# Rescheduling of next-batch preparation in the fused attention and mixture-of-experts kernel: key refresh by halves, router moved ahead, gates moved to the preceding batch, side work shifted to later steps

A Trainium2 kernel in raw Bass, reviewed for correctness before it was run.

## The reference

~~~python
import numpy as np
import jax
import jax.numpy as jnp
def _softmax(x, axis=-1):
    return jax.nn.softmax(x, axis=axis)
def _gelu(x):
    return jax.nn.gelu(x, approximate=True)
def _silu(x):
    return jax.nn.silu(x)
def _sigmoid(x):
    return jax.nn.sigmoid(x)
def _layernorm(x, axis=-1, eps=1e-05):
    m = jnp.mean(x, axis=axis, keepdims=True)
    v = jnp.var(x, axis=axis, keepdims=True)
    return (x - m) / jnp.sqrt(v + eps)
def _scatter_add(tgt, idx, src, axis=0):
    return tgt.at[idx].add(src)
def _segment_sum(src, seg, n):
    return jax.ops.segment_sum(src, seg, n)
kernel_name = 'mk_prb_d1_jaxref_r8_934f95'
def setup_inputs(seed: int=0):
    np.random.seed(seed)
    _w = jnp.asarray
    def _L0_attn_setup():
        import jax, jax.numpy as jnp
        import numpy as np
        D_MODEL, H, DK, DV = (128, 16, 64, 64)
        key = jax.random.key(seed)
        ks = jax.random.split(key, 9)
        s = lambda fan_in: 1.0 / np.sqrt(fan_in)
        return {'x': jax.random.normal(ks[0], (2, 256, D_MODEL), dtype=jnp.float32), 'Wq': jax.random.uniform(ks[1], (D_MODEL, H * DK), jnp.float32, -s(D_MODEL), s(D_MODEL)), 'bq': jax.random.uniform(ks[2], (H * DK,), jnp.float32, -s(D_MODEL), s(D_MODEL)), 'Wk': jax.random.uniform(ks[3], (D_MODEL, DK), jnp.float32, -s(D_MODEL), s(D_MODEL)), 'bk': jax.random.uniform(ks[4], (DK,), jnp.float32, -s(D_MODEL), s(D_MODEL)), 'Wv': jax.random.uniform(ks[5], (D_MODEL, DV), jnp.float32, -s(D_MODEL), s(D_MODEL)), 'bv': jax.random.uniform(ks[6], (DV,), jnp.float32, -s(D_MODEL), s(D_MODEL)), 'Wo': jax.random.uniform(ks[7], (H * DV, D_MODEL), jnp.float32, -s(H * DV), s(H * DV)), 'bo': jax.random.uniform(ks[8], (D_MODEL,), jnp.float32, -s(H * DV), s(H * DV))}
    _L0_attn_in = _L0_attn_setup()
    def _L0_ffn_setup():
        import jax, jax.numpy as jnp
        import numpy as np
        TOP_K = 2
        EPS = 1e-10
        key = jax.random.key(seed)
        k1, k2, k3, k4 = jax.random.split(key, 4)
        B, S, H, E = (4, 256, 128, 8)
        tokens = jax.random.normal(k1, (B, S, H), dtype=jnp.float32)
        router_w = jax.random.normal(k2, (E, H), dtype=jnp.float32) * (1.0 / np.sqrt(H))
        router_b = jax.random.normal(k3, (E,), dtype=jnp.float32) * 0.01
        expert_weights = jax.random.normal(k4, (E, H, H), dtype=jnp.float32) * (1.0 / np.sqrt(H))
        return {'tokens': tokens, 'router_w': router_w, 'router_b': router_b, 'expert_weights': expert_weights}
    _L0_ffn_in = _L0_ffn_setup()
    _d = {'L0_attn_x': _L0_attn_in['x'], 'L0_attn_Wq': _L0_attn_in['Wq'], 'L0_attn_bq': _L0_attn_in['bq'], 'L0_attn_Wk': _L0_attn_in['Wk'], 'L0_attn_bk': _L0_attn_in['bk'], 'L0_attn_Wv': _L0_attn_in['Wv'], 'L0_attn_bv': _L0_attn_in['bv'], 'L0_attn_Wo': _L0_attn_in['Wo'], 'L0_attn_bo': _L0_attn_in['bo'], 'L0_ffn_router_w': _L0_ffn_in['router_w'], 'L0_ffn_router_b': _L0_ffn_in['router_b'], 'L0_ffn_expert_weights': _L0_ffn_in['expert_weights']}
    _x0 = _d['L0_attn_x']
    _d['L0_attn_x'] = jax.random.normal(jax.random.fold_in(jax.random.key(seed), 1), (8, 512, 128), dtype=_x0.dtype)
    del _x0
    return _d
def reference(L0_attn_x, L0_attn_Wq, L0_attn_bq, L0_attn_Wk, L0_attn_bk, L0_attn_Wv, L0_attn_bv, L0_attn_Wo, L0_attn_bo, L0_ffn_router_w, L0_ffn_router_b, L0_ffn_expert_weights):
    def _L0_attn_ref(x, Wq, bq, Wk, bk, Wv, bv, Wo, bo):
        import jax, jax.numpy as jnp
        import numpy as np
        D_MODEL, H, DK, DV = (128, 16, 64, 64)
        B, S, _ = x.shape
        q = (x @ Wq + bq).reshape(B, S, H, DK)
        k = x @ Wk + bk
        v = x @ Wv + bv
        scores = jnp.einsum('bshd,btd->bhst', q, k) / np.sqrt(DK).astype(x.dtype)
        w = jax.nn.softmax(scores, axis=-1)
        out = jnp.einsum('bhst,btd->bshd', w, v).reshape(B, S, H * DV)
        return out @ Wo + bo
    def _L0_ffn_ref(tokens, router_w, router_b, expert_weights):
        import jax, jax.numpy as jnp
        import numpy as np
        TOP_K = 2
        EPS = 1e-10
        B, S, H = tokens.shape
        E = expert_weights.shape[0]
        logits = jnp.einsum('bsh,eh->bse', tokens, router_w) + router_b
        probs = jax.nn.softmax(logits, axis=-1)
        top_p, top_i = jax.lax.top_k(probs, TOP_K)
        w = top_p / (jnp.sum(top_p, axis=-1, keepdims=True) + EPS)
        x = tokens.reshape(-1, H)
        idx = top_i.reshape(-1, TOP_K)
        wf = w.reshape(-1, TOP_K)
        y_all = jnp.einsum('nh,ehd->ned', x, expert_weights)
        y_k = jnp.take_along_axis(y_all, idx[:, :, None], axis=1)
        out = jnp.einsum('nk,nkh->nh', wf, y_k)
        acc = jnp.clip(jnp.sum(wf, axis=-1), EPS, None)
        out = (out / acc[:, None]).reshape(B, S, H)
        scale = 1.0 + jnp.sum(w, axis=-1, keepdims=True) * EPS
        return out * scale
    x = L0_attn_x
    xn = _layernorm(x, axis=-1)
    x = x + _L0_attn_ref(xn, L0_attn_Wq, L0_attn_bq, L0_attn_Wk, L0_attn_bk, L0_attn_Wv, L0_attn_bv, L0_attn_Wo, L0_attn_bo) + _L0_ffn_ref(xn, L0_ffn_router_w, L0_ffn_router_b, L0_ffn_expert_weights)
    return x
_drawn_inputs = setup_inputs
def setup_inputs(seed=0):
    import zlib
    import numpy as np
    out = dict(_drawn_inputs(seed))
    spreads = {}
    factors = {'L0_attn_Wq': 6.265,
     'L0_attn_bq': 8.0,
     'L0_attn_Wk': 6.35,
     'L0_attn_bk': 64.0,
     'L0_attn_Wv': 3.809,
     'L0_attn_bo': 3.744,
     'L0_attn_bv': 2.719}
    for name, (base, spread) in spreads.items():
        noise = np.random.default_rng([zlib.crc32(name.encode()), seed]).standard_normal(out[name].shape)
        drawn = base * np.exp(spread * noise) if base else spread * noise
        out[name] = jnp.asarray(drawn.astype(out[name].dtype))
    for name, factor in factors.items():
        out[name] = (out[name] * factor).astype(out[name].dtype)
    return out
~~~

## The kernel before

This version passed the check below.

Parts that the change does not touch are left out, as marked.

~~~python
from contextlib import ExitStack
import concourse.bass as bass
from concourse import mybir
F32 = mybir.dt.float32
F32R = mybir.dt.float32r
F16 = mybir.dt.float16
I32 = mybir.dt.int32
ALU = mybir.AluOpType
ACT = mybir.ActivationFunctionType
AX = mybir.AxisListType
P = 128
B, S, D = 8, 512, 128
H, DK = 16, 64
EXPERTS = 8
T = S // P
PAIRS = H // 2
UNITS = B * H
HALF = EXPERTS // 2
VW = 2 * DK + 1
VS = VW + 1
LN_EPS = 1e-5
MOE_EPS = 1e-10
RSQRT_MAGIC = 0x5F3759DF
SIDE_PAIR = 4
NEWTON = 4
EXP_TOP = 8.0
LN_EXP_TOP = 2.0794415416798357
VALUE_TOP = 1024.0
SCALE = float(DK) ** -0.5
LN_STEPS = 2 + 1 + 2 + 3 * NEWTON
GATE_STEPS = 29
# ... lines 32 to 36 left out
WCOLS = WE0 + EXPERTS * D
# ... lines 38 to 40 left out
CCOLS = RANK0 + EXPERTS
def live(b, h, ahead):
    return not isinstance(b, int) or 0 <= H * b + h + ahead < UNITS
def build(nc, x, weights, wo, columns, out):
    ctx = ExitStack()
    with ctx:
        def sb(name, shape, dt):
            return ctx.enter_context(nc.sbuf_tensor(name, shape, dt))
        def ps(name, shape, dt=F32):
            return ctx.enter_context(nc.psum_tensor(name, shape, dt))
        def sem(name):
            return ctx.enter_context(nc.semaphore(name))
# ... lines 53 to 144 left out
        def _(sp):
            sp.dma_start(x_sb[:, 0:T * D].rearrange("p (t d) -> p t d", t=T),
                         x[0].rearrange("(t p) d -> p t d", p=P)).then_inc(x_in[0], 16)
            sp.dma_start(cols[:, :], columns).then_inc(cols_in, 16)
            sp.dma_start(w_raw[:, 0:WE0], weights[:, 0:WE0]).then_inc(w_in, 16)
            sp.dma_start(w_raw[:, WE0:], weights[:, WE0:]).then_inc(experts_in, 16)
            for i in range(1, B):
                sp.dma_start(x_sb[:, i * T * D:(i + 1) * T * D].rearrange("p (t d) -> p t d", t=T),
                             x[i].rearrange("(t p) d -> p t d", p=P)).then_inc(x_in[1] if i == 1 else x_rest_in, 16)
            sp.dma_start(wo_sb[:, :], wo).then_inc(wo_in, 16)
            def value(v):
# ... lines 156 to 192 left out
        def _(pool):
# ... lines 194 to 206 left out
            def add_parts(u, h, bank):
                pool.wait_ge(o_parts_set, u * 2 + (bank + 1))
                tiles = slice(2 * bank, 2 * bank + 2)
                head = slice((h % 2) * DK, (h % 2) * DK + DK)
                nc.gpsimd.tensor_tensor(o_pair[:, (h // 2) % 2, tiles, head], o_parts[:, h % 2, tiles, 0:DK],
                                        o_parts[:, h % 2, tiles, DK:2 * DK], ALU.add).then_inc(o_pair_set, 1)
# ... lines 213 to 223 left out
                    slot(b, h)
            over_batches(pool, body)
            for h in range(H, H + 3):
                slot(B - 1, h)
        @block.scalar
        def _(act):
            act.wait_ge(w_in, 16)
            nc.scalar.activation(w_hi[:, 0:WE0], w_raw[:, 0:WE0], ACT.Copy).then_inc(w_hi_set, 1)
            def xt_high(b):
                act.wait_ge(xt_up, b + 1)
                nc.scalar.activation(xt_hi[:, :], side_ps[:, :], ACT.Copy).then_inc(xt_hi_set, 1)
            def k_high(b):
                act.wait_ge(k_up, b + 1)
                nc.scalar.activation(k_hi_next[:, :], side_ps[:, :], ACT.Identity,
                                     bias=cols[:, BK0:BK0 + 1]).then_inc(k_hi_next_set, 1)
            def k_current(b):
                if live(b, 0, -H):
                    act.wait_ge(scores_up, b * (H * T))
                act.wait_ge(k_hi_next_set, b + 1)
                nc.scalar.activation(k_hi[:, :], k_hi_next[:, :].bitcast(F32), ACT.Copy).then_inc(k_hi_set, 1)
            def v_transposed(b):
                act.wait_ge(v_up, b + 1)
                nc.scalar.activation(v_t[:, :], side_ps[:, :], ACT.Identity,
                                     bias=cols[:, BV0:BV0 + 1]).then_inc(v_t_set, 1)
            def v_high(b):
                act.wait_ge(vt_up, b + 1)
                nc.scalar.activation(v_next[:, :].rearrange("p (t c) -> p t c", t=T)[:, :, DK:2 * DK],
                                     side_ps[:, :].rearrange("p (t c) -> p t c", t=T)[:, :, 0:DK],
                                     ACT.Copy).then_inc(v_hi_set, 1)
            def v_unit_current(b):
                if live(b, 0, -H):
                    act.wait_ge(ot_set, b * PAIRS)
                act.wait_ge(v_scaled_set, b + 1)
                nc.scalar.activation(v_unit[:, :], v_unit_next[:, :], ACT.Copy).then_inc(v_unit_set, 1)
            def exp_logits(b):
                act.wait_ge(shifted_set, b + 1)
                nc.scalar.activation(probs[:, 0, :, :], logits[:, 1, :, :], ACT.Exp).then_inc(exp_logits_set, 1)
            def q_high(j, p):
                act.wait_ge(q_up, j + 1)
                for dst in (q_even, q_odd):
                    nc.scalar.activation(dst[:, p % 4, :], q_bank(p)[:, :], ACT.Identity,
                                         bias=cols[:, BQ0 + p % PAIRS:BQ0 + p % PAIRS + 1]).then_inc(q_hi_set, 1)
            def exponentials(u, h, tt):
                act.wait_ge(scores_up, u * T + (tt + 1))
                nc.scalar.activation(e_hi[:, h % 4, tt, :], score_ps[:, tt % 2, :], ACT.Exp,
                                     scale=SCALE)
                if not (isinstance(u, int) and u == 0):
                    act.wait_ge(e_lo_set, u * T + (tt - T + 1))
                nc.scalar.activation(e_full[:, tt, :], score_ps[:, tt % 2, :], ACT.Exp,
                                     scale=SCALE).then_inc(exp_set, 1)
            def out_transposed(j, p, b):
                act.wait_ge(ot_up, j + 1)
                if p == 0:
                    act.wait_ge(v_unit_set, b + 1)
                nc.scalar.activation(o_t[:, p % PAIRS, :], work_ps[:, :], ACT.Copy,
                                     scale=v_unit[:, 0:1]).then_inc(ot_set, 1)
            def attention_out(b):
                act.wait_ge(wo_up, b + 1)
                nc.scalar.activation(attn_t[:, :], work_ps[:, :], ACT.Identity,
                                     bias=cols[:, BO0:BO0 + 1]).then_inc(attn_set, 1)
            act.wait_ge(cols_in, 16)
            act.wait_ge(consts_set, 6)
            xt_high(0)
            k_high(0)
            q_high(0, 0)
            v_transposed(0)
            q_high(1, 1)
            v_high(0)
            q_high(2, 2)
            act.wait_ge(experts_in, 16)
            nc.scalar.activation(w_hi[:, WE0:], w_raw[:, WE0:], ACT.Copy).then_inc(w_hi_set, 1)
            exp_logits(0)
            def slot(b, h):
                u = b * H + h
                if h == 0:
                    k_current(b)
                for tt in range(T):
                    if live(b, h, 0):
                        exponentials(u, h, tt)
                    if tt == 0 and h == 3 and live(b, h, 0):
                        v_unit_current(b)
                    if tt == 1:
                        if h == 10 and live(b, h, H):
                            xt_high(b + 1)
                        if h == 11 and live(b, h, H):
                            k_high(b + 1)
                        if h == 12 and live(b, h, H):
                            v_transposed(b + 1)
                        if h == 13 and live(b, h, H):
                            v_high(b + 1)
                    if tt == 3:
                        if h == 3 and live(b, h, -H):
                            attention_out(b - 1)
                        if h == 14 and live(b, h, H):
                            exp_logits(b + 1)
                    if tt == 2 + (h == 3) and h % 2 == 1 and live(b, h, 5):
                        q_high(b * PAIRS + (h + 1) // 2 + 2, (h + 1) // 2 + 2)
                    if tt == 2 and h % 2 == 0 and live(b, h, -4):
                        out_transposed(b * PAIRS + (h - 4) // 2, (h - 4) // 2, b)
            def body(b):
                for h in range(H):
                    slot(b, h)
            over_batches(act, body)
            for h in range(H, H + 3):
                slot(B - 1, h)
            attention_out(B - 1)
        @block.tensor
        def _(pe):
            work, side = [None], [None]
            def take(bank, next_reader, value):
                if bank[0] is not None:
                    pe.wait_ge(*bank[0])
                bank[0] = (next_reader, value)
            def product(dst, stationary, moving, sem_):
# ... lines 338 to 340 left out
                last = nc.tensor.matmul(dst, s_lo, m_hi, start=False, stop=True)
                if sem_ is not None:
                    last.then_inc(sem_, 1)
            def weight(a, n):
# ... lines 345 to 347 left out
            def transpose_xn(b):
                take(side, xt_lo_set, b + 1)
                pe.wait_ge(xn_set, b + 1)
                for t in range(T):
                    last = nc.tensor.transpose(side_ps[:, t * P:(t + 1) * P], xn[:, t, :], ident[:, :])
                last.then_inc(xt_up, 1)
            def project_k(b):
                take(side, k_lo_next_set, b + 1)
                pe.wait_ge(xt_hi_set, b + 1)
                pe.wait_ge(xt_lo_set, b + 1)
                product(side_ps[:, :], weight(KK0, 2 * DK), tokens(0, S), k_up)
            def project_v(b):
                take(side, v_t_set, b + 1)
                product(side_ps[:, :], weight(VV0, 2 * DK), tokens(0, S), v_up)
            def transpose_v(b):
                take(side, v_next_set, b + 1)
                pe.wait_ge(v_scaled_set, b + 1)
                for t in range(T):
                    last = nc.tensor.transpose(side_ps[:, t * P:(t + 1) * P], v_scaled[:, t * P:(t + 1) * P],
                                               ident[:, :])
                last.then_inc(vt_up, 1)
            def route(b):
                take(side, logits_set, b + 1)
                for t in range(T):
                    product(side_ps[:, t * EXPERTS:(t + 1) * EXPERTS], tokens(t * P, P), weight(RT0, EXPERTS),
                            router_up if t == T - 1 else None)
            def project_q(j, p, b_next):
                take(side if q_bank(p) is side_ps else work, q_lo_set, j + 1)
                if p == PAIRS:
                    pe.wait_ge(xt_hi_set, b_next + 1)
                    pe.wait_ge(xt_lo_set, b_next + 1)
                product(q_bank(p)[:, :], weight(WQ0 + (p % PAIRS) * P, P), tokens(0, S), q_up)
            def experts(b, item):
                t, half = item // 2, item % 2
                if isinstance(b, int) and b == 0 and item == 0:
                    pe.wait_ge(w_hi_set, 2)
                    pe.wait_ge(w_lo_set, 2)
                take(side, experts_step, (b * (2 * T) + (item + 1)) * HALF)
                product(side_ps[:, :], tokens(t * P, P), weight(WE0 + half * S, S), experts_up)
            def maxima(u, h, st):
                j2 = (h // 2) % 2
                if st == 0:
                    pe.wait_ge(q_full_in[j2], q_full_value(u, h))
                if not (isinstance(u, int) and u * T + st < 2):
                    pe.wait_ge(max_set, u * T + (st - 1))
                q = q_full_even if h % 2 == 0 else q_full_odd
                k = k_hi_next if h % H < 2 else k_hi
                nc.tensor.matmul(max_ps[:, st % 2, :], q[:, (h // 2) % 4, st * P:(st + 1) * P], k[:, :],
                                 start=True, stop=True).then_inc(max_up, 1)
            def q_full_value(u, h):
                if isinstance(u, int):
                    return 64 * (u // 4 + 1)
                return (u - h % 4) * 16 + 64
            def shift_row(u, h):
                take(side, shift_row_set, u + 1)
                pe.wait_ge(max_set, u * T + T)
                nc.tensor.transpose(side_ps[0:T, 0:P], neg_max[:, h % 4, :], ident[:, :]).then_inc(shift_up, 1)
            def scores(u, h, tt):
                if tt == 0:
                    pe.wait_ge(shift_in[h % 2], (u - h % 2) * 8 + 16)
                if not (isinstance(u, int) and u * T + tt < 2):
                    pe.wait_ge(exp_set, u * T + (tt - 1))
                n, keys = (h // 2) % 4, slice(tt * P, (tt + 1) * P)
                full, high, low = ((q_full_even, q_even, k_lo_even) if h % 2 == 0 else (q_full_odd, q_odd, k_lo_odd))
                nc.tensor.matmul(score_ps[:, tt % 2, :], k_hi[:, keys], full[:, n, :], start=True, stop=False)
                nc.tensor.matmul(score_ps[:, tt % 2, :], low[:, keys], high[:, n, :],
                                 start=False, stop=True).then_inc(scores_up, 1)
            def weighted_values(u, h, st):
                bank = st // 2
                if st == 0:
                    pe.wait_ge(e_lo_set, u * T + T)
                if st % 2 == 0 and not (isinstance(u, int) and u == 0):
                    pe.wait_ge(o_parts_set, u * 2 + (bank - 1))
                a = (st % 2) * VS
                for tt in range(T):
# ... lines 423 to 429 left out
            def transpose_out(j, p):
                take(work, ot_set, j + 1)
                pe.wait_ge(o_pair_set, j * 4 + 4)
                for t in range(T):
                    last = nc.tensor.transpose(work_ps[:, t * P:(t + 1) * P], o_pair[:, p % 2, t, :], ident[:, :])
                last.then_inc(ot_up, 1)
            def project_out(b, pairs):
                if pairs[0] == 0:
                    take(work, attn_set, b + 1)
                    pe.wait_ge(ot_set, (b + 1) * PAIRS)
                    pe.wait_ge(wo_in, 16)
                for p in pairs:
                    last = nc.tensor.matmul(work_ps[:, :], wo_sb[:, p * D:(p + 1) * D], o_t[:, p, :],
                                            start=(p == 0), stop=(p == PAIRS - 1))
                if p == PAIRS - 1:
                    last.then_inc(wo_up, 1)
            def transpose_final(b):
                take(work, final_set, b + 1)
                pe.wait_ge(attn_set, b + 1)
                for t in range(T):
                    last = nc.tensor.transpose(work_ps[:, t * P:(t + 1) * P], attn_t[:, t * P:(t + 1) * P],
                                               ident[:, :])
                last.then_inc(final_up, 1)
            pe.wait_ge(ident_set, 1)
            transpose_xn(0)
            pe.wait_ge(w_hi_set, 1)
            pe.wait_ge(w_lo_set, 1)
            project_k(0)
            project_q(0, 0, 0)
            project_v(0)
            project_q(1, 1, 0)
            transpose_v(0)
            project_q(2, 2, 0)
            route(0)
            pe.wait_ge(k_hi_next_set, 1)
            for u in (0, 1):
                for st in range(T):
                    maxima(u, u, st)
            shift_row(0, 0)
            def slot(b, h):
                u = b * H + h
                if h == 0:
                    if live(b, h, -2):
                        weighted_values(u - 2, h - 2, 0)
                    pe.wait_ge(k_hi_set, b + 1)
                    pe.wait_ge(k_lo_set, b + 1)
                if h == 2 and live(b, h, 0):
                    pe.wait_ge(v_cur_set, b + 1)
                if h == 14 and live(b, h, 2):
                    pe.wait_ge(k_hi_next_set, b + 2)
                for tt in range(T):
                    if live(b, h, 0):
                        scores(u, h, tt)
                    if live(b, h, -2) and not (h == 0 and tt == 0):
                        weighted_values(u - 2, h - 2, tt)
                    if tt == 0 and live(b, h, 1):
                        shift_row(u + 1, h + 1)
                    if live(b, h, 2):
                        maxima(u + 2, h + 2, tt)
                    if h == 3 and live(b, h, -H):
                        project_out(b - 1, range(2 * tt, 2 * tt + 2))
                    if tt == 0 and h == 5 and live(b, h, -H):
                        transpose_final(b - 1)
                    if tt == 1:
                        if 2 <= h < 2 + EXPERTS and live(b, h, 0):
                            experts(b, h - 2)
                        if h == 10 and live(b, h, H):
                            transpose_xn(b + 1)
                        if h == 11 and live(b, h, H):
                            project_k(b + 1)
                        if h == 12 and live(b, h, H):
                            project_v(b + 1)
                        if h == 13 and live(b, h, H):
                            transpose_v(b + 1)
                        if h == 14 and live(b, h, H):
                            route(b + 1)
                    if tt == 2 + (h == 3) and h % 2 == 1 and live(b, h, 5):
                        project_q(b * PAIRS + (h + 1) // 2 + 2, (h + 1) // 2 + 2, b + 1)
                    if tt == 2 and h % 2 == 0 and live(b, h, -4):
                        transpose_out(b * PAIRS + (h - 4) // 2, (h - 4) // 2)
            def body(b):
                if isinstance(b, int) and b == 0:
                    work[0], side[0] = (q_lo_set, 3), (shift_row_set, 1)
                else:
                    work[0], side[0] = (q_lo_set, b * PAIRS + 3), (shift_row_set, b * H + 1)
                for h in range(H):
                    slot(b, h)
            over_batches(pe, body)
            for h in range(H, H + 3):
                slot(B - 1, h)
            project_out(B - 1, range(PAIRS))
            transpose_final(B - 1)
        @block.vector
        def _(dve):
# ... lines 524 to 528 left out
            def wide(a):
                return a.rearrange("p (t o) -> p t o", o=1).broadcast_to([P, T, EXPERTS])
            def ln_statistics(b):
                first = b * LN_STEPS
                for t in range(T):
                    last = nc.vector.bn_stats(stats[:, t, :], x_sb[:, bass.ds((b * T + t) * D, D)])
                last.then_inc(ln_step, 1)
                dve.wait_ge(ln_step, first + 1)
                nc.vector.memset(half_bits[:, :], 0)
                for t in range(T):
                    last = nc.vector.bn_aggr(moments[:, t, :], stats[:, t, :])
                last.then_inc(ln_step, 1)
                dve.wait_ge(ln_step, first + 2)
                nc.vector.tensor_copy(mean[:, :], moments[:, :, 0])
                nc.vector.tensor_scalar(var_eps[:, :], moments[:, :, 1], LN_EPS, None, ALU.add).then_inc(ln_step, 1)
                dve.wait_ge(ln_step, first + 3)
            def ln_guess(b):
                first = b * LN_STEPS + 3
                nc.vector.tensor_scalar(half_bits[:, :], var_eps[:, :].bitcast(I32), 1, None,
                                        ALU.arith_shift_right).then_inc(ln_step, 1)
                dve.wait_ge(ln_step, first + 1)
                nc.vector.tensor_scalar(guess[:, 0, :], half_bits[:, :], -1.0, float(RSQRT_MAGIC), ALU.mult,
                                        ALU.add).then_inc(ln_step, 1)
                dve.wait_ge(ln_step, first + 2)
            def ln_newton(b, n):
                first = b * LN_STEPS + 5 + 3 * n
                y, y_next = guess[:, n, :].bitcast(F32), guess[:, n + 1, :].bitcast(F32)
                nc.vector.tensor_tensor(newton[:, 0, :], y, y, ALU.mult).then_inc(ln_step, 1)
                dve.wait_ge(ln_step, first + 1)
                nc.vector.scalar_tensor_tensor(out=newton[:, 1, :], in0=newton[:, 0, :], scalar=-0.5, in1=var_eps[:, :],
                                               op0=ALU.mult, op1=ALU.mult).then_inc(ln_step, 1)
                dve.wait_ge(ln_step, first + 2)
                nc.vector.scalar_tensor_tensor(out=y_next, in0=newton[:, 1, :], scalar=1.5, in1=y,
                                               op0=ALU.add, op1=ALU.mult).then_inc(ln_step, 1)
                dve.wait_ge(ln_step, first + 3)
            def normalise(b):
                for t in range(T):
                    last = nc.vector.tensor_scalar(xn[:, t, :], x_sb[:, bass.ds((b * T + t) * D, D)], mean[:, t:t + 1],
                                                   guess[:, NEWTON, t:t + 1].bitcast(F32), ALU.subtract, ALU.mult)
                last.then_inc(xn_set, 1)
            def low_weights(n, a, z):
                dve.wait_ge(w_hi_set, n)
                nc.vector.tensor_tensor(w_lo[:, a:z], w_raw[:, a:z], w_hi[:, a:z].bitcast(F32),
                                        ALU.subtract).then_inc(w_lo_set, 1)
            def xt_low(b):
                dve.wait_ge(xt_hi_set, b + 1)
                nc.vector.tensor_tensor(xt_lo[:, :], side_ps[:, :], xt_hi[:, :].bitcast(F32),
                                        ALU.subtract).then_inc(xt_lo_set, 1)
            def k_low(b):
                dve.wait_ge(k_hi_next_set, b + 1)
                nc.vector.scalar_tensor_tensor(out=k_lo_next[:, :], in0=side_ps[:, :], scalar=cols[:, BK0:BK0 + 1],
                                               in1=k_hi_next[:, :].bitcast(F32), op0=ALU.add,
                                               op1=ALU.subtract).then_inc(k_lo_next_set, 1)
            def k_current(b):
                if live(b, 0, -H):
                    dve.wait_ge(scores_up, b * (H * T))
                dve.wait_ge(k_lo_next_set, b + 1)
                nc.vector.tensor_copy(k_lo_even[0:DK, :], k_lo_next[0:DK, :].bitcast(F32))
                nc.vector.tensor_copy(k_lo_odd[DK:P, :], k_lo_next[DK:P, :].bitcast(F32)).then_inc(k_lo_set, 1)
            def scale_v(b):
                dve.wait_ge(v_t_set, b + 1)
                nc.vector.tensor_reduce(v_absmax[:, :], v_t[:, :], AX.X, ALU.max,
                                        apply_absolute_value=True).then_inc(v_step, 1)
                dve.wait_ge(v_step, b * 3 + 1)
                nc.vector.tensor_scalar(v_unit_next[:, :], v_absmax[:, :], 1e-30, 1.0 / VALUE_TOP, ALU.max,
                                        ALU.mult).then_inc(v_step, 1)
                dve.wait_ge(v_step, b * 3 + 2)
                nc.vector.reciprocal(v_scale[:, :], v_unit_next[:, :]).then_inc(v_step, 1)
                dve.wait_ge(v_step, b * 3 + 3)
                nc.vector.tensor_scalar(v_scaled[:, :], v_t[:, :], v_scale[:, 0:1], None,
                                        ALU.mult).then_inc(v_scaled_set, 1)
            def v_low(b):
                dve.wait_ge(v_hi_set, b + 1)
                nxt = v_next[:, :].rearrange("p (t c) -> p t c", t=T)
# ... lines 603 to 605 left out
            def v_current(b):
                if live(b, 0, -H):
                    dve.wait_ge(pv_up, b * (2 * H))
                nc.vector.tensor_copy(v_cur[:, :], v_next[:, :]).then_inc(v_cur_set, 1)
            def shift_logits(b):
                dve.wait_ge(router_up, b + 1)
                bias = cols[:, RB0:RB0 + EXPERTS].rearrange("p (o e) -> p o e", o=1).broadcast_to([P, T, EXPERTS])
# ... lines 613 to 626 left out
            def row(i):
                return small[:, i, :]
            def gates_softmax(b):
                dve.wait_ge(exp_logits_set, b + 1)
                gate[:] = b, 1
                step(nc.vector.tensor_reduce(row(2), probs[:, 0, :, :], AX.X, ALU.add))
                step(nc.vector.reciprocal(row(3), row(2)))
                step(nc.vector.tensor_tensor(probs[:, 1, :, :], probs[:, 0, :, :], wide(row(3)), ALU.mult))
            def gates_first(b):
                choose(0, probs[:, 1, :, :], row(4))
                step(nc.vector.scalar_tensor_tensor(out=probs[:, 2, :, :], in0=onehot[:, 0, :, :], scalar=-2.0,
                                                    in1=probs[:, 1, :, :], op0=ALU.mult, op1=ALU.add))
            def gates_second(b):
                choose(1, probs[:, 2, :, :], row(5))
            def gates_weights(b):
                step(nc.vector.tensor_tensor(row(6), row(4), row(5), ALU.add))
                step(nc.vector.tensor_scalar(row(7), row(6), MOE_EPS, None, ALU.add))
# ... lines 644 to 646 left out
                step(nc.vector.tensor_tensor(row(11), row(9), row(10), ALU.add))
            def gates_factor(b):
                step(nc.vector.tensor_scalar(row(12), row(11), MOE_EPS, None, ALU.max))
                step(nc.vector.reciprocal(row(13), row(12)))
# ... lines 651 to 653 left out
                step(nc.vector.tensor_tensor(row(17), row(10), row(15), ALU.mult))
            def gates_spread(b):
                step(nc.vector.tensor_tensor(gate_parts[:, 0, :, :], onehot[:, 0, :, :], wide(row(16)), ALU.mult))
                step(nc.vector.tensor_tensor(gate_parts[:, 1, :, :], onehot[:, 1, :, :], wide(row(17)), ALU.mult))
# ... lines 658 to 661 left out
            def experts(b, item):
# ... lines 663 to 665 left out
                for e in range(HALF):
# ... lines 667 to 669 left out
                    nc.vector.scalar_tensor_tensor(
                        out=acc, in0=side_ps[:, e * D:(e + 1) * D],
                        scalar=gates[:, t, half * HALF + e:half * HALF + e + 1],
                        in1=acc, op0=ALU.mult, op1=ALU.add).then_inc(experts_step, 1)
            def q_low(j, p):
                dve.wait_ge(q_hi_set, j * 2 + 2)
                nc.vector.scalar_tensor_tensor(out=q_lo[:, p % 2, :], in0=q_bank(p)[:, :],
# ... lines 677 to 679 left out
            def maxima(u, h, st):
                dve.wait_ge(max_up, u * T + (st + 1))
                nc.vector.tensor_reduce(neg_max[:, h % 4, st:st + 1], max_ps[:, st % 2, :], AX.X, ALU.max,
                                        negate=True).then_inc(max_set, 1)
            def shift_row(u, h):
                dve.wait_ge(shift_up, u + 1)
                nc.vector.tensor_scalar(shift_rows[:, h % 2, :], side_ps[0:T, 0:P], LN_EXP_TOP / SCALE, None,
# ... lines 687 to 695 left out
            def normalise_out(u, h, bank):
                src, tiles, r = pair_of_tiles(h, bank)
                dve.wait_ge(recip_set, u * 2 + (bank + 1))
                if not (isinstance(u, int) and u < 2):
                    dve.wait_ge(o_pair_set, u * 2 + (bank - 3))
                nc.vector.tensor_tensor(o_parts[:, h % 2, tiles, :], src[:, :, 0:2 * DK],
                                        r.broadcast_to([P, 2, 2 * DK]), ALU.mult).then_inc(o_parts_set, 1)
            def final(b):
                dve.wait_ge(final_up, b + 1)
                acc = x_sb[:, bass.ds(b * (T * D), T * D)]
                nc.vector.tensor_tensor(acc, work_ps[:, :], acc, ALU.add).then_inc(final_set, 1)
            dve.wait_ge(x_in[0], 16)
            ln_statistics(0)
            ln_guess(0)
            for n in range(NEWTON):
                ln_newton(0, n)
            normalise(0)
            low_weights(1, 0, WE0)
            dve.wait_ge(cols_in, 16)
            dve.wait_ge(consts_set, 6)
            for t in range(T):
                last = nc.vector.tensor_copy(rank[:, t, :], cols[:, RANK0:RANK0 + EXPERTS])
            last.then_inc(rank_set, 1)
            dve.wait_ge(rank_set, 1)
            xt_low(0)
            k_low(0)
            q_low(0, 0)
            scale_v(0)
            q_low(1, 1)
            v_low(0)
            for st in range(T):
                maxima(0, 0, st)
            q_low(2, 2)
            shift_logits(0)
            for st in range(T):
                maxima(1, 1, st)
            shift_row(0, 0)
            def slot(b, h):
                u = b * H + h
                if h == 0:
                    k_current(b)
                if h == 2 and live(b, h, 0):
                    v_current(b)
                if live(b, h, -3):
                    invert_denominators(u - 3, h - 3, 1)
                if h == 4 and live(b, h, 4):
                    q_low(b * PAIRS + SIDE_PAIR, SIDE_PAIR)
                if live(b, h, 1):
                    shift_row(u + 1, h + 1)
                if live(b, h, -3):
                    normalise_out(u - 3, h - 3, 1)
                for tt in range(T):
                    if tt == 1 and live(b, h, -2):
                        invert_denominators(u - 2, h - 2, 0)
                    if live(b, h, 2):
                        maxima(u + 2, h + 2, tt)
                    if tt == 1 and live(b, h, -2):
                        normalise_out(u - 2, h - 2, 0)
                    if tt == 0:
                        if h == 5 and live(b, h, -H):
                            final(b - 1)
                        if h == 0:
                            gates_softmax(b)
                        if h == 1 and live(b, h, 0):
                            gates_weights(b)
                        if h == 8 and live(b, h, H):
                            ln_newton(b + 1, 0)
                            ln_newton(b + 1, 1)
                    if tt == 1:
                        if h % 2 == 0 and h != 4 and live(b, h, 4) and not (isinstance(b, int) and b == 0 and h == 0):
                            q_low(b * PAIRS + h // 2 + 2, h // 2 + 2)
                        if 2 <= h < 2 + EXPERTS and live(b, h, 0):
                            experts(b, h - 2)
                        if h == 0:
                            gates_first(b)
                    if tt == 2:
                        if h == 1 and live(b, h, 0):
                            gates_factor(b)
                            if isinstance(b, int) and b == 0:
                                low_weights(2, WE0, WCOLS)
                        if h == 6 and live(b, h, H):
                            dve.wait_ge(*((x_in[1], 16) if isinstance(b, int) else (x_rest_in, 16 * (B - 2))))
                            ln_statistics(b + 1)
                        if h == 7 and live(b, h, H):
                            ln_guess(b + 1)
                        if h == 8 and live(b, h, H):
                            ln_newton(b + 1, 2)
                            ln_newton(b + 1, 3)
                        if h == 9 and live(b, h, H):
                            normalise(b + 1)
                        if h == 10 and live(b, h, H):
                            xt_low(b + 1)
                        if h == 11 and live(b, h, H):
                            k_low(b + 1)
                        if h == 12 and live(b, h, H):
                            scale_v(b + 1)
                        if h == 13 and live(b, h, H):
                            v_low(b + 1)
                        if h == 14 and live(b, h, H):
                            shift_logits(b + 1)
                    if tt == 3:
                        if h == 0:
                            gates_second(b)
                        if h == 1 and live(b, h, 0):
                            gates_spread(b)
            def body(b):
                for h in range(H):
                    slot(b, h)
            over_batches(dve, body)
            for h in range(H, H + 3):
                slot(B - 1, h)
            final(B - 1)
_OUT = (B, S, D)
def kernel(**inputs):
    import numpy as np
    import concourse.bacc as bacc
    from concourse.bass_utils import run_bass_kernel_spmd
    g = {k.removeprefix("L0_attn_").removeprefix("L0_ffn_"): np.asarray(v) for k, v in inputs.items()}
    weights = np.concatenate([g["Wk"], g["Wk"], g["Wv"], g["Wv"], g["router_w"].T, g["Wq"],
                              g["expert_weights"].transpose(1, 0, 2).reshape(D, EXPERTS * D)], axis=1)
    wo = g["Wo"].reshape(PAIRS, P, D).transpose(1, 0, 2).reshape(P, PAIRS * D)
    columns = np.concatenate([
        g["bq"].reshape(PAIRS, P).T, np.tile(g["bk"], 2)[:, None], np.tile(g["bv"], 2)[:, None], g["bo"][:, None],
# ... lines 819 to 823 left out
    args = [nc.dram_tensor(f"in_{n}", a.shape, F32, kind="ExternalInput").ap() for n, a in arrays.items()]
    args.append(nc.dram_tensor("out_0", _OUT, F32, kind="ExternalOutput").ap())
# ... lines 826 to 829 left out
~~~

## The change

The change removes stalls at the start of each batch. The current keys (`k_hi`, `k_lo_even`, `k_lo_odd`) are now refreshed in two halves during slot 15 of the batch before, each half as soon as the last scores that use it are done, and TensorE waits for each half separately. Routing and the expert gates of the next batch move ahead into slots 11 to 15, and LayerNorm of the next batch is spread over slots 0 to 10. The side products, the projections of q and the output transposes move one step later inside a slot, so that their inputs are ready when TensorE reaches them.

~~~diff
--- before.py
+++ after.py
@@ -235,13 +235,14 @@
             def k_high(b):
                 act.wait_ge(k_up, b + 1)
                 nc.scalar.activation(k_hi_next[:, :], side_ps[:, :], ACT.Identity,
                                      bias=cols[:, BK0:BK0 + 1]).then_inc(k_hi_next_set, 1)
-            def k_current(b):
+            def k_current(b, half):
                 if live(b, 0, -H):
-                    act.wait_ge(scores_up, b * (H * T))
+                    act.wait_ge(scores_up, b * (H * T) + (2 * half - 2))
                 act.wait_ge(k_hi_next_set, b + 1)
-                nc.scalar.activation(k_hi[:, :], k_hi_next[:, :].bitcast(F32), ACT.Copy).then_inc(k_hi_set, 1)
+                keys = slice(half * (S // 2), (half + 1) * (S // 2))
+                nc.scalar.activation(k_hi[:, keys], k_hi_next[:, keys].bitcast(F32), ACT.Copy).then_inc(k_hi_set, 1)
             def v_transposed(b):
                 act.wait_ge(v_up, b + 1)
                 nc.scalar.activation(v_t[:, :], side_ps[:, :], ACT.Identity,
                                      bias=cols[:, BV0:BV0 + 1]).then_inc(v_t_set, 1)
@@ -292,35 +293,37 @@
             q_high(2, 2)
             act.wait_ge(experts_in, 16)
             nc.scalar.activation(w_hi[:, WE0:], w_raw[:, WE0:], ACT.Copy).then_inc(w_hi_set, 1)
             exp_logits(0)
+            k_current(0, 0)
+            k_current(0, 1)
             def slot(b, h):
                 u = b * H + h
-                if h == 0:
-                    k_current(b)
                 for tt in range(T):
                     if live(b, h, 0):
                         exponentials(u, h, tt)
+                    if tt % 2 == 1 and h == 15 and live(b, h, 1):
+                        k_current(b + 1, tt // 2)
                     if tt == 0 and h == 3 and live(b, h, 0):
                         v_unit_current(b)
-                    if tt == 1:
+                    if tt == 2:
                         if h == 10 and live(b, h, H):
                             xt_high(b + 1)
-                        if h == 11 and live(b, h, H):
+                        if h == 12 and live(b, h, H):
                             k_high(b + 1)
-                        if h == 12 and live(b, h, H):
+                        if h == 13 and live(b, h, H):
                             v_transposed(b + 1)
-                        if h == 13 and live(b, h, H):
+                        if h == 14 and live(b, h, H):
                             v_high(b + 1)
                     if tt == 3:
                         if h == 3 and live(b, h, -H):
                             attention_out(b - 1)
-                        if h == 14 and live(b, h, H):
+                        if h == 11 and live(b, h, H):
                             exp_logits(b + 1)
-                    if tt == 2 + (h == 3) and h % 2 == 1 and live(b, h, 5):
-                        q_high(b * PAIRS + (h + 1) // 2 + 2, (h + 1) // 2 + 2)
-                    if tt == 2 and h % 2 == 0 and live(b, h, -4):
-                        out_transposed(b * PAIRS + (h - 4) // 2, (h - 4) // 2, b)
+                        if h % 2 == 1 and live(b, h, 5):
+                            q_high(b * PAIRS + (h + 1) // 2 + 2, (h + 1) // 2 + 2)
+                        if h % 2 == 0 and live(b, h, -4):
+                            out_transposed(b * PAIRS + (h - 4) // 2, (h - 4) // 2, b)
             def body(b):
                 for h in range(H):
                     slot(b, h)
             over_batches(act, body)
@@ -367,8 +370,10 @@
                                                ident[:, :])
                 last.then_inc(vt_up, 1)
             def route(b):
                 take(side, logits_set, b + 1)
+                pe.wait_ge(xt_hi_set, b + 1)
+                pe.wait_ge(xt_lo_set, b + 1)
                 for t in range(T):
                     product(side_ps[:, t * EXPERTS:(t + 1) * EXPERTS], tokens(t * P, P), weight(RT0, EXPERTS),
                             router_up if t == T - 1 else None)
             def project_q(j, p, b_next):
@@ -470,43 +475,44 @@
                 u = b * H + h
                 if h == 0:
                     if live(b, h, -2):
                         weighted_values(u - 2, h - 2, 0)
-                    pe.wait_ge(k_hi_set, b + 1)
-                    pe.wait_ge(k_lo_set, b + 1)
                 if h == 2 and live(b, h, 0):
                     pe.wait_ge(v_cur_set, b + 1)
                 if h == 14 and live(b, h, 2):
                     pe.wait_ge(k_hi_next_set, b + 2)
                 for tt in range(T):
+                    if h == 0 and tt % 2 == 0:
+                        pe.wait_ge(k_hi_set, b * 2 + (tt // 2 + 1))
+                        pe.wait_ge(k_lo_set, b * 2 + (tt // 2 + 1))
                     if live(b, h, 0):
                         scores(u, h, tt)
+                    if tt == 1 and live(b, h, 1):
+                        shift_row(u + 1, h + 1)
                     if live(b, h, -2) and not (h == 0 and tt == 0):
                         weighted_values(u - 2, h - 2, tt)
-                    if tt == 0 and live(b, h, 1):
-                        shift_row(u + 1, h + 1)
                     if live(b, h, 2):
                         maxima(u + 2, h + 2, tt)
                     if h == 3 and live(b, h, -H):
                         project_out(b - 1, range(2 * tt, 2 * tt + 2))
                     if tt == 0 and h == 5 and live(b, h, -H):
                         transpose_final(b - 1)
-                    if tt == 1:
+                    if tt == 2:
                         if 2 <= h < 2 + EXPERTS and live(b, h, 0):
                             experts(b, h - 2)
                         if h == 10 and live(b, h, H):
                             transpose_xn(b + 1)
                         if h == 11 and live(b, h, H):
+                            route(b + 1)
+                        if h == 12 and live(b, h, H):
                             project_k(b + 1)
-                        if h == 12 and live(b, h, H):
+                        if h == 13 and live(b, h, H):
                             project_v(b + 1)
-                        if h == 13 and live(b, h, H):
+                        if h == 14 and live(b, h, H):
                             transpose_v(b + 1)
-                        if h == 14 and live(b, h, H):
-                            route(b + 1)
-                    if tt == 2 + (h == 3) and h % 2 == 1 and live(b, h, 5):
+                    if tt == 3 and h % 2 == 1 and live(b, h, 5):
                         project_q(b * PAIRS + (h + 1) // 2 + 2, (h + 1) // 2 + 2, b + 1)
-                    if tt == 2 and h % 2 == 0 and live(b, h, -4):
+                    if tt == 3 and h % 2 == 0 and live(b, h, -4):
                         transpose_out(b * PAIRS + (h - 4) // 2, (h - 4) // 2)
             def body(b):
                 if isinstance(b, int) and b == 0:
                     work[0], side[0] = (q_lo_set, 3), (shift_row_set, 1)
@@ -578,14 +584,15 @@
                 dve.wait_ge(k_hi_next_set, b + 1)
                 nc.vector.scalar_tensor_tensor(out=k_lo_next[:, :], in0=side_ps[:, :], scalar=cols[:, BK0:BK0 + 1],
                                                in1=k_hi_next[:, :].bitcast(F32), op0=ALU.add,
                                                op1=ALU.subtract).then_inc(k_lo_next_set, 1)
-            def k_current(b):
+            def k_current(b, half):
                 if live(b, 0, -H):
-                    dve.wait_ge(scores_up, b * (H * T))
+                    dve.wait_ge(scores_up, b * (H * T) + (2 * half - 2))
                 dve.wait_ge(k_lo_next_set, b + 1)
-                nc.vector.tensor_copy(k_lo_even[0:DK, :], k_lo_next[0:DK, :].bitcast(F32))
-                nc.vector.tensor_copy(k_lo_odd[DK:P, :], k_lo_next[DK:P, :].bitcast(F32)).then_inc(k_lo_set, 1)
+                keys = slice(half * (S // 2), (half + 1) * (S // 2))
+                nc.vector.tensor_copy(k_lo_even[0:DK, keys], k_lo_next[0:DK, keys].bitcast(F32))
+                nc.vector.tensor_copy(k_lo_odd[DK:P, keys], k_lo_next[DK:P, keys].bitcast(F32)).then_inc(k_lo_set, 1)
             def scale_v(b):
                 dve.wait_ge(v_t_set, b + 1)
                 nc.vector.tensor_reduce(v_absmax[:, :], v_t[:, :], AX.X, ALU.max,
                                         apply_absolute_value=True).then_inc(v_step, 1)
@@ -729,76 +736,70 @@
             shift_logits(0)
             for st in range(T):
                 maxima(1, 1, st)
             shift_row(0, 0)
+            k_current(0, 0)
+            k_current(0, 1)
+            def gates_of(b, first, h, tt):
+                piece = {(0, 0): gates_softmax, (0, 1): gates_first, (1, 0): gates_second,
+                         (2, 0): gates_weights, (2, 3): gates_factor, (3, 0): gates_spread}
+                if (h - first, tt) in piece:
+                    piece[h - first, tt](b)
             def slot(b, h):
                 u = b * H + h
-                if h == 0:
-                    k_current(b)
                 if h == 2 and live(b, h, 0):
                     v_current(b)
                 if live(b, h, -3):
                     invert_denominators(u - 3, h - 3, 1)
-                if h == 4 and live(b, h, 4):
-                    q_low(b * PAIRS + SIDE_PAIR, SIDE_PAIR)
-                if live(b, h, 1):
-                    shift_row(u + 1, h + 1)
-                if live(b, h, -3):
                     normalise_out(u - 3, h - 3, 1)
                 for tt in range(T):
+                    if tt == 1 and live(b, h, 1):
+                        shift_row(u + 1, h + 1)
                     if tt == 1 and live(b, h, -2):
                         invert_denominators(u - 2, h - 2, 0)
                     if live(b, h, 2):
                         maxima(u + 2, h + 2, tt)
                     if tt == 1 and live(b, h, -2):
                         normalise_out(u - 2, h - 2, 0)
                     if tt == 0:
+                        if h % 2 == 0 and live(b, h, 4) and not (isinstance(b, int) and b == 0 and h == 0):
+                            q_low(b * PAIRS + h // 2 + 2, h // 2 + 2)
                         if h == 5 and live(b, h, -H):
                             final(b - 1)
-                        if h == 0:
-                            gates_softmax(b)
-                        if h == 1 and live(b, h, 0):
-                            gates_weights(b)
-                        if h == 8 and live(b, h, H):
-                            ln_newton(b + 1, 0)
-                            ln_newton(b + 1, 1)
+                        if h == 10 and live(b, h, H):
+                            normalise(b + 1)
                     if tt == 1:
-                        if h % 2 == 0 and h != 4 and live(b, h, 4) and not (isinstance(b, int) and b == 0 and h == 0):
-                            q_low(b * PAIRS + h // 2 + 2, h // 2 + 2)
+                        if h % 2 == 1 and h < 2 * NEWTON and live(b, h, H):
+                            if h == 1:
+                                ln_guess(b + 1)
+                            ln_newton(b + 1, h // 2)
+                    if tt == 2:
                         if 2 <= h < 2 + EXPERTS and live(b, h, 0):
                             experts(b, h - 2)
-                        if h == 0:
-                            gates_first(b)
-                    if tt == 2:
-                        if h == 1 and live(b, h, 0):
-                            gates_factor(b)
-                            if isinstance(b, int) and b == 0:
-                                low_weights(2, WE0, WCOLS)
-                        if h == 6 and live(b, h, H):
-                            dve.wait_ge(*((x_in[1], 16) if isinstance(b, int) else (x_rest_in, 16 * (B - 2))))
-                            ln_statistics(b + 1)
-                        if h == 7 and live(b, h, H):
-                            ln_guess(b + 1)
-                        if h == 8 and live(b, h, H):
-                            ln_newton(b + 1, 2)
-                            ln_newton(b + 1, 3)
-                        if h == 9 and live(b, h, H):
-                            normalise(b + 1)
+                        if isinstance(b, int) and b == 0 and h == 1:
+                            low_weights(2, WE0, WCOLS)
                         if h == 10 and live(b, h, H):
                             xt_low(b + 1)
                         if h == 11 and live(b, h, H):
+                            shift_logits(b + 1)
+                        if h == 12 and live(b, h, H):
                             k_low(b + 1)
-                        if h == 12 and live(b, h, H):
+                        if h == 13 and live(b, h, H):
                             scale_v(b + 1)
-                        if h == 13 and live(b, h, H):
+                        if h == 14 and live(b, h, H):
                             v_low(b + 1)
-                        if h == 14 and live(b, h, H):
-                            shift_logits(b + 1)
+                        if h == 15 and live(b, h, 1):
+                            k_current(b + 1, 0)
                     if tt == 3:
-                        if h == 0:
-                            gates_second(b)
-                        if h == 1 and live(b, h, 0):
-                            gates_spread(b)
+                        if h == 0 and live(b, h, H):
+                            dve.wait_ge(*((x_in[1], 16) if isinstance(b, int) else (x_rest_in, 16 * (B - 2))))
+                            ln_statistics(b + 1)
+                        if h == 15 and live(b, h, 1):
+                            k_current(b + 1, 1)
+                    if live(b, h, H):
+                        gates_of(b + 1, 12, h, tt)
+                    if isinstance(b, int) and b == 0 and h < 2:
+                        gates_of(0, 0, 2 * h + tt // 2, (tt % 2) * (3 if h == 1 else 1))
             def body(b):
                 for h in range(H):
                     slot(b, h)
             over_batches(dve, body)
~~~

## The check

The check is the build for the chip, then a run in the instruction-level simulator with its race detector on. The run must end, and the outputs must be finite and agree with the reference within bounds. The ways it can end:

A. it passes
B. a data race: two accesses to the same memory (SBUF, PSUM or DRAM) that nothing orders, a PSUM bank conflict among them
C. a semaphore race: a wait that different increments can meet, or an increment or clear that is not ordered with a wait and can change what the wait sees
D. deadlock or hang: instructions wait on each other for ever, whether the build finds the cycle, the simulator stops, or the run times out
E. NaN or inf turns up in an output or on the way
F. wrong values: finite, but they differ from the reference by more than the check allows
G. a read of memory that was never written or still holds another tile's data, or an access out of bounds
H. the build refuses the kernel: no space, an operand or instruction that the hardware rules do not allow, or a check of the builder such as low-precision accumulation
I. the chip stops the program with an error

## The review, before the run

**Split key refresh, the riskiest part.** ScalarE writes `k_hi` and VectorE writes `k_lo_even` and `k_lo_odd`.

- Write after read is safe. Half 0 waits for `scores_up` ≥ 64b−2, which is steps 0 and 1 of the old batch's last unit, and those are the last readers of keys 0–255. Half 1 waits for 64b.
- The other reader of `k_hi` is `maxima`. In slots 14 and 15 it works on units 0 and 1 of the next batch, so it reads `k_hi_next`. Its last read of the old `k_hi` is in slot 13.
- Counts agree: two increments per batch against `b * 2 + (tt // 2 + 1)`. The preamble supplies both halves for batch 0, and `live(b, h, 1)` stops a ninth batch.

Read after write is where it breaks. The old code waited for the whole of `k_hi` in slot 0, ahead of every read of it there. Now TensorE waits for 2b+1 at tt=0 and for 2b+2 only at tt=2. That covers `scores`, which slices `keys`. But slot 0 also runs `maxima(u + 2, h + 2, tt)`, whose head is 2. The line `k = k_hi_next if h % H < 2 else k_hi` then picks `k_hi`, and the matmul streams `k[:, :]`, all 512 keys. At tt=0 and tt=1 it reads columns 256–511 before the wait for half 1.

Other orderings that might save these two reads:
- `scores(u,0,0)` waits `exp_set` ≥ 4u−1 and `scores(u,0,1)` waits ≥ 4u. The latter is met by the exponential of (u−1, 3), which ScalarE issues just before `k_current(b, 1)`.
- `max_set` for the two calls is 4(u+2)−1 and 4(u+2). Both are met by VectorE in slot 15 and follow no ScalarE key copy.
- `q_full_in[1]` concerns pair 1, whose `q_high` is in slot 13.
- `shift_in` and `shift_row_set` come from slot 15, tt=1.
- VectorE's `q_low` in slot 0 does follow ScalarE's slot 15 `q_high`, but it comes after the `maxima` reductions that these waits name.

Nothing orders the half-1 write before the reads. In batch 0 the same hole exists: `k_hi_set` ≥ 1 is met by `k_current(0, 0)` alone. There the copy is probably finished in time, since TensorE also waits for the first shift DMA, so an uninitialised read is unlikely.

In later batches the timing is adverse. TensorE may start at `exp_set` 4u−1. ScalarE then still has two 512-wide exponentials, about 0.6 µs each by the Trainium skill's "ScalarE: Activation LUTs", and then the copy of about 0.4 µs. The read would see the previous batch's keys and give unit 2 a wrong row maximum. Wrong values or an fp16 overflow could follow, but a race detector should report first.

**Side bank.** Order is shift_row (tt=1), then experts, transpose_xn, route, project_k, project_v, transpose_v (tt=2). `project_q` for pair 4 comes at slot 3, tt=3. Each release comes from a VectorE or ScalarE step placed before the next `take`. The reset `(shift_row_set, b*H+1)` still names the last user. Safe.

**Work bank.** `project_out` at slot 3 needs `ot_set` 8b from ScalarE at slot 2, tt=3. `transpose_final` needs the slot 4 copy. There is no cycle, and the reset to `b*PAIRS+3` is right.

**Route.** It now precedes `project_k`, and it gained its own `xt_hi_set` and `xt_lo_set` waits. Safe.

**Gates.** The order stays shift_logits, exp_logits, six pieces. Batch 0 maps all six pieces into slots 0 and 1. Later batches finish in slot 15, after the last experts read `gates` in slot 9.

**LayerNorm.** The step order gives 17 increments as before. `xn` is rewritten only after its transpose was consumed.

**q chain.** Project and high at odd slots, tt=3, low at the next even slot, tt=0; the counts hold.

**Shapes and numerics.** The half slices keep partitions and dtypes; no new operand form appears.

**Least trust:** `maxima` for head 2 in slot 0, tt=0 and 1, reading all of `k_hi` behind a half wait.

A 4%, B 86%, C 2%, D 2%, E 1%, F 3%, G 1%, H 0.5%, I 0.5%

Forecast: B.

## The result

The version failed with a data race.

~~~text
RaceCondition: Single-core race (core 0)
READ(k_hi) without proper synchronization with prior op WRITE(k_hi) which is Activation instruction #15, but this READ is only synchronized with Activation instructions through #14.
Prior Instruction I-1284 : ACT Activation wait:S[k_hi_next_set]>=1 out=[dt.float32r@k_hi_set+256:[[512, 128], [1, 256]]] in=[dt.float32@k_hi_next_set+256:[[512, 128], [1, 256]], 0, 1, 0] func=ActivationFunctionType.Copy  update:S[k_hi_set]++1
Current Instruction I-2617 :  PE Matmult wait:S[max_set]>=7 out=[dt.float32@max_ps_set:[[1024, 128], [1, 512]]] in=[dt.float32r@k_hi_set:[[512, 128], [1, 512]], dt.float32r@q_full_even_set+512:[[2048, 128], [1, 128]]] start_tensor_calc=True stop_tensor_calc=True tile_size=(128, 128) tile_position=(0, 0)  update:S[max_up]++1
~~~

## The repair

A later version passed the same check. Against the failing version:

~~~diff
--- before.py
+++ after.py
@@ -390,19 +390,19 @@
                 take(side, experts_step, (b * (2 * T) + (item + 1)) * HALF)
                 product(side_ps[:, :], tokens(t * P, P), weight(WE0 + half * S, S), experts_up)
             def maxima(u, h, st):
                 j2 = (h // 2) % 2
                 if st == 0:
                     pe.wait_ge(q_full_in[j2], q_full_value(u, h))
                 if not (isinstance(u, int) and u * T + st < 2):
                     pe.wait_ge(max_set, u * T + (st - 1))
                 q = q_full_even if h % 2 == 0 else q_full_odd
-                k = k_hi_next if h % H < 2 else k_hi
+                k = k_hi_next if h % H < 4 else k_hi
                 nc.tensor.matmul(max_ps[:, st % 2, :], q[:, (h // 2) % 4, st * P:(st + 1) * P], k[:, :],
                                  start=True, stop=True).then_inc(max_up, 1)
             def q_full_value(u, h):
                 if isinstance(u, int):
                     return 64 * (u // 4 + 1)
                 return (u - h % 4) * 16 + 64
             def shift_row(u, h):
                 take(side, shift_row_set, u + 1)
                 pe.wait_ge(max_set, u * T + T)
@@ -733,23 +733,21 @@
             for st in range(T):
                 maxima(0, 0, st)
             q_low(2, 2)
             shift_logits(0)
             for st in range(T):
                 maxima(1, 1, st)
             shift_row(0, 0)
             k_current(0, 0)
             k_current(0, 1)
-            def gates_of(b, first, h, tt):
-                piece = {(0, 0): gates_softmax, (0, 1): gates_first, (1, 0): gates_second,
-                         (2, 0): gates_weights, (2, 3): gates_factor, (3, 0): gates_spread}
-                if (h - first, tt) in piece:
-                    piece[h - first, tt](b)
+            gate_pieces = (gates_softmax, gates_first, gates_second, gates_weights, gates_factor, gates_spread)
+            ahead = {(12, 0): 0, (12, 1): 1, (13, 0): 2, (14, 0): 3, (14, 3): 4, (15, 0): 5}
+            at_once = {(0, 0): 0, (0, 1): 1, (0, 2): 2, (1, 0): 3, (1, 1): 4, (1, 2): 5}
             def slot(b, h):
                 u = b * H + h
                 if h == 2 and live(b, h, 0):
                     v_current(b)
                 if live(b, h, -3):
                     invert_denominators(u - 3, h - 3, 1)
                     normalise_out(u - 3, h - 3, 1)
                 for tt in range(T):
                     if tt == 1 and live(b, h, 1):
@@ -789,22 +787,22 @@
                             v_low(b + 1)
                         if h == 15 and live(b, h, 1):
                             k_current(b + 1, 0)
                     if tt == 3:
                         if h == 0 and live(b, h, H):
                             dve.wait_ge(*((x_in[1], 16) if isinstance(b, int) else (x_rest_in, 16 * (B - 2))))
                             ln_statistics(b + 1)
                         if h == 15 and live(b, h, 1):
                             k_current(b + 1, 1)
-                    if live(b, h, H):
-                        gates_of(b + 1, 12, h, tt)
-                    if isinstance(b, int) and b == 0 and h < 2:
-                        gates_of(0, 0, 2 * h + tt // 2, (tt % 2) * (3 if h == 1 else 1))
+                    if (h, tt) in ahead and live(b, h, H):
+                        gate_pieces[ahead[h, tt]](b + 1)
+                    if isinstance(b, int) and b == 0 and (h, tt) in at_once:
+                        gate_pieces[at_once[h, tt]](0)
             def body(b):
                 for h in range(H):
                     slot(b, h)
             over_batches(dve, body)
             for h in range(H, H + 3):
                 slot(B - 1, h)
             final(B - 1)
 _OUT = (B, S, D)
 def kernel(**inputs):
~~~

## Which parts matter

Each of these was run through the same check:

- only the part of the repair at lines 399 to 399 (from `k = k_hi_next if h % H < 2 else k_hi`) of the failing version: passed the check

## Why

**The fault.** The change lets TensorE enter slot 0 with only half of the new keys guaranteed:

`pe.wait_ge(k_hi_set, b * 2 + (tt // 2 + 1))`, under `if h == 0 and tt % 2 == 0`.

At tt=0 this asks for 2b+1, the copy of columns 0–255. The second copy is waited for only at tt=2. That suits `scores`, which reads `k_hi[:, keys]` with `keys` a 128-column block per tt.

The same slot also calls `maxima(u + 2, h + 2, tt)`. For h=0 that is head 2, so `k = k_hi_next if h % H < 2 else k_hi` selects `k_hi`, and the matmul reads `k[:, :]`, all 512 columns. The calls at tt=0 and tt=1 stand before the wait for half 1. The earlier version waited for the whole of `k_hi` in slot 0 ahead of every read of it there, so the choice of buffer at head 2 was safe there.

**Matching the message.**
- The read waits for `S[max_set]>=7`. With `u * T + (st - 1)` and T=4, u=2 and st=0 give 7.
- The stationary operand starts at `q_full_even_set+512`, which is pair 1 of an even head, st=0. The call is therefore `maxima(2, 2, 0)`, made in batch 0, slot 0, tt=0.
- The moving operand is `k_hi_set:[[512, 128], [1, 512]]`, every column.
- The write goes to `k_hi_set+256`, 256 columns wide, and waits for `k_hi_next_set` ≥ 1: it is `k_current(0, 1)`.
- ScalarE's preamble issues w_hi, xt_high, k_high, two for q_high, v_transposed, two for q_high, v_high, two for q_high, w_hi, exp_logits, then the two key halves. That makes fifteen instructions. Number 14 is half 0 and number 15 is half 1. Being synchronised "through #14" is exactly what `k_hi_set` ≥ 1 gives.

No other wait in front of this matmul reaches instruction 15. In batch 0, `scores(0, 0, 0)` and `scores(0, 0, 1)` skip the `exp_set` wait because `u * T + tt < 2`. The `max_set` count comes from VectorE reductions that follow no copy into `k_hi`.

**The repair.** `k = k_hi_next if h % H < 4 else k_hi` moves heads 2 and 3, issued in slots 0 and 1, to `k_hi_next`. The run of that line alone passed, so it decides the matter.

It is a cure and does not merely silence the check:
- `k_hi` is a copy of `k_hi_next`, so the operand has the same values.
- `k_hi_next` is complete by then. TensorE waits `pe.wait_ge(k_hi_next_set, 1)` in the preamble and `pe.wait_ge(k_hi_next_set, b + 2)` at slot 14.
- It is not overwritten too early. `k_high(b + 1)` waits on `k_up` from `project_k(b + 1)`, which TensorE issues in slot 12, after these reads in program order.

From slot 0, tt=2 on, TensorE has waited for both halves. Head 3 in slot 1 was therefore already ordered, and a bound of 3 should be enough for the race (not run).

**Unrelated lines.** The replacement of `gates_of` by `gate_pieces`, `ahead` and `at_once` schedules the same six pieces at the same (h, tt). In batch 0 the old arithmetic gives (0,0), (0,1), (0,2), (1,0), (1,1), (1,2), which are the keys of `at_once`. It has no part in the fault.

**Not settled.** The result prints one report. By the code, the read at tt=1 and the same reads in later batches are equally unordered, but no run shows them. Nor does any run show whether values would have been wrong.

## On a chip

The fault is real on a chip in principle, since the Trainium skill's page "Trainium Architecture — The Big Picture" says engines run in parallel and only semaphores order them: a late ScalarE copy would leave TensorE reading unwritten columns in batch 0 or the previous batch's keys later, and so possibly a wrong row maximum. Whether the timing would let that happen, and whether a wrong shift would alter the output beyond the bounds, is not shown by any run.

## The review in hindsight

The review was right in letter and place. The deciding step was to ask for every TensorE reader of `k_hi` in slot 0, not only for `scores`, which the half waits were shaped for. It found that `maxima(u + 2, h + 2, tt)` has head 2 there, that the condition `h % H < 2` sends it to `k_hi`, and that `k[:, :]` covers the half not yet waited for. It then went through the other waits that might have covered the read by accident (`exp_set`, `max_set`, `q_full_in`, `shift_in`, `shift_row_set`) and closed each.

It dwelt on later batches, where the timing looks adverse, and called batch 0 "the same hole". The report came from batch 0, where it said that `k_hi_set` ≥ 1 is met by `k_current(0, 0)` alone. That is the ordering the message prints, and there was no need for the copy to be late in fact. The result contradicts no step of the argument.

## What to carry to other kernels

When one wait for a whole buffer is split into waits for parts, list every reader of that buffer between the first part's wait and the last, and compare the columns each one reads with the parts already waited for. Readers that run ahead for another unit, and choose their buffer by a head or batch condition, are easily missed. If a complete upstream copy holds the same values, reading that copy until the last part has been waited for takes those reads off the split buffer; check then that the copy's own write and its next overwrite are ordered with the read. The race detector here reported the missing order itself, naming the last instruction that the wait did cover.
